# A change to a kernel

A Trainium2 kernel in raw Bass. Each change is traced through the code before it is run; then its result is given, and at the end why.

## The inputs

From the reference program:

~~~python
kernel_name = 'mk_lm_tower_d1_tok_ids1024_r4_df337a'
~~~

The reference program's inputs, by name, type and shape:

~~~text
x: int32 [8, 512]
L0_tok_weight: float32 [8000, 256]
L0_attn_w_aq: float32 [256, 8, 128]
L0_attn_w_ak: float32 [256, 8, 128]
L0_attn_w_av: float32 [256, 8, 128]
L0_attn_w_ao: float32 [8, 128, 256]
L0_ffn_Wr: float32 [256, 8]
L0_ffn_W1: float32 [8, 256, 1024]
L0_ffn_b1: float32 [8, 1024]
L0_ffn_W2: float32 [8, 1024, 256]
L0_ffn_b2: float32 [8, 256]
~~~

## The kernel

This version passes the check below. Parts that the changes do not touch are left out, as marked.

~~~python
import concourse.bass as bass
from concourse import mybir
from concourse.alu_op_type import AluOpType as ALU
from contextlib import ExitStack
F32 = mybir.dt.float32
F32R = mybir.dt.float32r
BF16 = mybir.dt.bfloat16
I32 = mybir.dt.int32
ACT = mybir.ActivationFunctionType
AX = mybir.AxisListType
P = 128
B, T, M = 8, 512, 256
H, D = 8, 128
VOCAB = 8000
N = B * T
TB = T // P
KT = M // P
NB = N // P
E, DI, TOPK = 8, 1024, 1024
# ... lines 20 to 22 left out
ROW_AT = {ib: k for k, (ib, _, _, _) in enumerate(ROWS)}
P_COLS = sum((ib + 1) * P for ib in range(TB))
PT_COL = {0: 0, 1: 512, 2: 896, 3: 1152}
# ... lines 26 to 32 stand in the diff
            return ctx.enter_context(nc.sbuf_tensor(name, shape, dt))
        def sem(name):
            return ctx.enter_context(nc.semaphore(name))
        w_qkv = {k: [sb(f"w{k}_{p}", [P, KT, H * D], F32R) for p in ("hi", "lo")] for k in "qkv"}
# ... lines 37 to 43 left out
        xn = h2
# ... lines 45 to 50 left out
        xT = [sb(f"xT_{p}", [P, KT, T], F32R) for p in ("hi", "lo")]
        q_cos, q_sin = sb("q_cos", [P, T]), sb("q_sin", [P, T])
        k_cos, k_sin = sb("k_cos", [P, T]), sb("k_sin", [P, T])
# ... lines 54 to 59 left out
        row_sum = sb("row_sum", [P, 2, TB])
        row_inv = sb("row_inv", [P, 2, TB])
        pT = [sb(f"pT_{p}", [P, P_COLS], F32R) for p in ("hi", "lo")]
# ... lines 63 to 75 stand in the diff
            if isinstance(count, int) and count <= 0:
                return
            eng.wait_ge(s[name], count)
        def alone(eng):
            eng.sem_inc(s["apart"], 1)
        def batches(eng, body):
            body(0, range(8), lambda h: h >= 0)
            for b in range(1, B - 1):
                body(b, range(8), lambda h: True)
            body(B - 1, range(11), lambda h: h < H)
        wsrc = {k: a[f"w{k}"].rearrange("(t p) n -> p t n", p=P) for k in "qkv"}
        wraw = {k: x2[:, 8 * i:8 * i + 8, :].rearrange("p (t g) m -> p t (g m)", t=KT)
                for i, k in enumerate("qkv")}
        wraw_o = x2[:, 24:32, :]
        out_b = a["out"].rearrange("(b p) m -> p b m", p=P)
        rows_b = a["rows"].rearrange("(b p) m -> p b m", p=P)
        @block.sync
        def _(sp):
            sp.dma_start(ids[:], a["ids"][0]).then_inc(s["ids_in"], 16)
            sp.dma_start(wraw["q"], wsrc["q"]).then_inc(s["wq_in"], 16)
            sp.dma_start(ident[:], a["ident"][:, :]).then_inc(s["tables_in"], 16)
            sp.dma_start(mask_f, a["mask"][:, :]).then_inc(s["tables_in"], 16)
            sp.dma_start(rope_t[:], a["rope"][:, :, :]).then_inc(s["tables_in"], 16)
            sp.wait_ge(s["emb_in"], 16 * TB)
            for k in "kv":
                sp.dma_start(wraw[k], wsrc[k]).then_inc(s[f"w{k}_in"], 16)
            sp.dma_start(wraw_o, a["wo"].rearrange("h d m -> d h m")).then_inc(s["wo_in"], 16)
            sp.dma_start(wr[:], a["wr"].rearrange("(t p) e -> p t e", p=P))\
                .then_inc(s["wr_in"], 16)
            def store_h2(b):
                after(sp, "r_evac", b + 1)
                sp.dma_start(out_b[:, bass.ds(b * TB, TB), :], h2[:]).then_inc(s["h2_out"], 16)
# ... lines 108 to 111 left out
            def body(b, slots, ok):
# ... lines 113 to 116 left out
                sp.dma_start(emb_res[:], emb[:]).then_inc(s["res_in"], 16)
                if len(slots) == H:
                    sp.dma_start(ids[:], a["ids"][b + 1]).then_inc(s["ids_in"], 16)
# ... lines 120 to 124 left out
        def _(pool):
# ... lines 126 to 144 left out
            def rsqrt2(b):
                after(pool, "aggr2_done", b + 1)
                alone(pool)
                nc.gpsimd.tensor_scalar(rstd2[:], mean_var2[:, :, 1], EPS, None, ALU.add)\
                    .then_inc(s["var2_eps"], 1)
                after(pool, "var2_eps", b + 1)
                nc.gpsimd.tensor_tensor(rstd2[:], rstd2[:], neg_half[:], ALU.pow)\
                    .then_inc(s["rstd2_done"], 1)
            def norm(b, h, ks):
                alone(pool)
                for k in ks:
                    ib, _, _, col = ROWS[k]
                    pr = prob[:, h % 2, col:col + (ib + 1) * P]
                    nc.gpsimd.tensor_scalar(pr, pr, row_inv[:, h % 2, k:k + 1], 1.0,
                                            ALU.mult, ALU.mult).then_inc(s["norm_done"], 1)
            def add(b, h, x):
                n = b * H + h
                if x == "q":
                    cos, sin = q_cos, q_sin
                    after(pool, "q_swap", n + 1)
                    nc.gpsimd.tensor_tensor(sin[:], sin[:], rope_t[:, 1, :], ALU.mult)\
                        .then_inc(s["q_sin"], 1)
# ... lines 167 to 170 left out
                nc.gpsimd.tensor_tensor(cos[:], cos[:], sin[:], ALU.add).then_inc(s[f"{x}_add"], 1)
            def low(b, h, x):
# ... lines 173 to 175 left out
                nc.gpsimd.tensor_tensor(out[1][:, h % 2, :], cos[:], out[0][:, h % 2, :].bitcast(F32),
                                        ALU.subtract).then_inc(s[f"{x}_lo"], 1)
# ... lines 178 to 206 left out
        def _(act):
            def hi_of(out, in_, name):
                nc.scalar.activation(out, in_, ACT.Copy).then_inc(s[name], 1)
# ... lines 210 to 232 left out
            def qk_high(b, h, x):
                n = b * H + h
                cos, out = (q_cos, qT) if x == "q" else (k_cos, kT)
# ... lines 236 to 238 left out
            def swap(b, h):
# ... lines 240 to 242 left out
                nc.scalar.activation(q_sin[0:64, :], proj_ps[0][64:128, :], ACT.Copy)
                nc.scalar.activation(q_sin[64:128, :], proj_ps[0][0:64, :], ACT.Copy)\
                    .then_inc(s["q_swap"], 1)
            def v_high(b, h, i):
                t = V_SLOT[h][i]
# ... lines 248 to 253 stand in the diff
            xt(0)
            act.wait_ge(s["wv_in"], 16)
            hi_of(w_qkv["v"][0][:], wraw["v"], "w_hi")
            def body(b, slots, ok):
                for h in slots:
# ... lines 259 to 286 left out
                    if ok(h - 1):
                        exp(b, h - 1, 2)
                    if ok(h - 2):
# ... lines 290 to 296 stand in the diff
                nc.vector.tensor_tensor(out, in_, hi.bitcast(F32), ALU.subtract)\
                    .then_inc(s[name], 1)
            def stats_of(b, blocks):
                after(dve, "emb_in", (b + 1) * 16 * TB)
                for tb in blocks:
                    nc.vector.bn_stats(stats[:, tb, :], emb[:, tb, :]).then_inc(s["stats_done"], 1)
            def aggregate(b):
                after(dve, "stats_done", TB * (b + 1))
                alone(dve)
                for tb in range(TB):
                    last = nc.vector.bn_aggr(mean_var[:, tb, :], stats[:, tb, :])
                last.then_inc(s["aggr_done"], 1)
            def normalise(b):
                after(dve, "rstd_done", b + 1)
                after(dve, "h2_out", 16 * (b - 1))
                after(dve, "xt_tr", KT * b)
                for tb in range(TB):
                    last = nc.vector.tensor_scalar(xn[:, tb, :], emb[:, tb, :], mean_var[:, tb, 0:1],
                                                   rstd[:, tb:tb + 1], ALU.subtract, ALU.mult)
                last.then_inc(s["xn_ready"], 1)
            def xt(b):
                for kt in range(KT):
# ... lines 319 to 326 left out
            def turn_k(b, h):
# ... lines 328 to 333 left out
                nc.vector.tensor_tensor(k_sin[64:128, :], ps[0:64, :], rope_t[64:128, 1, :], ALU.mult)\
                    .then_inc(s["k_rope"], 1)
# ... lines 336 to 341 left out
            def minimum(b, h, k):
# ... lines 343 to 345 left out
                nc.vector.tensor_tensor_reduce(prob[:, h % 2, col:col + w], s_ps[bk][:, pc:pc + w],
# ... lines 347 to 349 left out
                    .then_inc(s["s_min"], 1)
# ... lines 351 to 363 left out
            def stats2_of(b, blocks):
# ... lines 365 to 367 left out
                last.then_inc(s["stats2_done"], 1)
            def aggregate2(b):
# ... lines 370 to 373 left out
                last.then_inc(s["aggr2_done"], 1)
            def normalise2(b, blocks):
# ... lines 376 to 378 left out
                for tb in blocks:
                    nc.vector.tensor_scalar(
                        x2[:, bass.ds(b * TB + tb, 1), :].rearrange("p o m -> p (o m)"),
                        h2[:, tb, :], mean_var2[:, tb, 0:1], rstd2[:, tb:tb + 1],
                        ALU.subtract, ALU.mult).then_inc(s["x2_ready"], 1)
# ... lines 384 to 460 left out
        def _(pe):
# ... lines 462 to 490 left out
            def values(b, h, i):
# ... lines 492 to 494 left out
                products(proj_ps[i][:], [([t[:, kt, jb * P:(jb + 1) * P] for t in xT],
                                          [w[:, kt, g * 512:(g + 1) * 512] for w in w_qkv["v"]])
                                         for kt in range(KT)]).then_inc(s["v_proj"], 1)
# ... lines 498 to 531 left out
            def output(b, h, half):
# ... lines 533 to 539 left out
                for ib in (2 * half, 2 * half + 1):
                    last = products(r_ps[half][:, (ib % 2) * M:(ib % 2 + 1) * M],
                                    [([x[:, ib * P:(ib + 1) * P] for x in oT],
                                      [w[:, hh, :] for w in w_o])],
                                    start=hh == 0 and ib % 2 == 0,
# ... lines 545 to 556 stand in the diff
                        project(b, h, "q")
                        if isinstance(b, int) and b == 0 and h == 0:
                            pe.wait_ge(s["w_lo"], 2)
# ... lines 560 to 565 left out
                    if ok(h - 1):
                        after(pe, "q_lo", n)
                        after(pe, "k_lo", n)
                        after(pe, "s_min", TB * (n - 1))
                        scores(b, h - 1, [0])
                        scores(b, h - 1, [1, 2])
                    if live:
                        if isinstance(b, int) and b == 0 and h == 0:
                            pe.wait_ge(s["w_lo"], 3)
                        for i in range(len(V_SLOT[h])):
# ... lines 576 to 581 stand in the diff
                        after(pe, "norm_done", TB * (n - 2) + 4)
                        turn(b, h - 2, 1)
                    if ok(h - 3):
                        output(b, h - 3, 1)
                    if ok(h - 1):
                        after(pe, "s_min", TB * (n - 1) + 1)
                        scores(b, h - 1, [3])
# ... lines 589 to 600 stand in the diff
            return ctx.enter_context(nc.sbuf_tensor(name, shape, dt))
        def ps(name, shape=(P, 512)):
            return ctx.enter_context(nc.psum_tensor(name, list(shape), F32))
# ... lines 604 to 610 stand in the diff
        expert_i, expert_f = sb("expert_i", [P, E, P // E], I32), sb("expert_f", [P, P])
        own_i, own_f = sb("own_i", [P, 1], I32), sb("own_f", [P, 1])
        x2_flat = x2[:].rearrange("p b m -> p (b m)")
# ... lines 614 to 619 left out
        ITERATIONS = 15
        step_bits = sb("step_bits", [P, ITERATIONS, 3], I32)
# ... lines 622 to 636 left out
        iota_i = sb("iota_i", [P, LIST_A], I32)
        iota32 = sb("iota32", [P, LIST_A], BF16)
        blk_i = sb("blk_i", [P, NB], I32)
        blk_no = sb("blk_no", [P, NB], BF16)
        tok_i = sb("tok_i", [P, 1], I32)
        tok_no = sb("tok_no", [P, 1])
        hot_a = sb("hot_a", [P, NB, LIST_A], BF16)
        hot_b = sb("hot_b", [P, NB, 3, LIST_A], BF16)
        list_tok = sb("list_tok", [LIST_A, LIST_A])
        list_f = sb("list_f", [LIST_A, LIST_A])
        tokens = [sb(f"tokens{e}", [P, CH], I32) for e in range(E)]
        raw1, raw2 = sb("raw1", [P, KT, DI]), sb("raw2", [P, DT, M])
        w1 = [[sb(f"w1_{i}{p}", [P, KT, DI], F32R) for p in ("hi", "lo")] for i in range(2)]
        w2 = [[sb(f"w2_{i}{p}", [P, DT, M], F32R) for p in ("hi", "lo")] for i in range(2)]
        b1_rows = sb("b1_rows", [E * DT, P])
        b1 = sb("b1", [P, E * DT])
        b1_e = [sb(f"b1_e{i}", [P, DT]) for i in range(2)]
        b2 = from_x2(E * M).rearrange("p (e m) -> p e m", m=M)
        got = [from_x2(CH * ROW).rearrange("p (c m) -> p c m", m=ROW) for i in range(2)]
        gate = [sb(f"gate{i}", [P, CH]) for i in range(2)]
        xT = [[sb(f"e_xT{i}{p}", [P, KT, TOPK], F32R) for p in ("hi", "lo")] for i in range(2)]
        hid = sb("hid", [P, 2, HALF])
        hT = [sb(f"hT_{p}", [P, 4, HALF], F32R) for p in ("hi", "lo")]
        y = [sb(f"y{i}", [P, TB, M]) for i in range(2)]
        up_ps = [ps("up0"), ps("up1")]
# ... lines 662 to 672 stand in the diff
        s = {n: ctx.enter_context(nc.semaphore(n)) for n in names} | shared
        block = ctx.enter_context(nc.Block())
        def after(eng, name, count):
            if isinstance(count, int) and count <= 0:
                return
            eng.wait_ge(s[name], count)
        def alone(eng):
            eng.sem_inc(s["e_apart"], 1)
        STEPS = 2 * DT
        RING = 4
        LAG = 2
        def experts(eng, body):
            for e in range(E):
                body(e, e % 2, e + 1 < E, e + 2 < E)
        def wide(x):
            return x.unsqueeze(2).to_broadcast([P, E, NB])
        @block.sync
        def _(sp):
            def load(e):
                after(sp, "w_lo2", 2 * e)
                sp.dma_start(raw1[:], a["w1"][e].rearrange("(t p) n -> p t n", p=P))\
                    .then_inc(s["raw_in"], 16)
                sp.dma_start(raw2[:], a["w2"][e].rearrange("(t p) m -> p t m", p=P))\
                    .then_inc(s["raw_in"], 16)
            sp.dma_start(groups_f[:], a["groups"][:, :, :]).then_inc(s["c_in"], 16)
            sp.dma_start(b1_rows[:], a["b1"].rearrange("e (t p) -> (e t) p", p=P))\
                .then_inc(s["c_in"], 16)
            load(0)
# ... lines 701 to 710 stand in the diff
            experts(sp, lambda e, i, more, more2: load(e + 1) if more else None)
            for half in range(2):
                sp.wait_ge(s[f"added{half}"], 16 * TB * E)
        @block.gpsimd
        def _(pool):
            nc.gpsimd.memset(neg_half[:], -0.5).then_inc(s["r_const"], 1)
            nc.gpsimd.iota(expert_i[:], [[1, E], [0, P // E]], base=0, channel_multiplier=0)\
                .then_inc(s["c_const"], 1)
            nc.gpsimd.iota(tok_i[:], [[1, 1]], base=0, channel_multiplier=1)\
                .then_inc(s["c_const"], 1)
            pool.wait_ge(s["r_const"], 1)
            pool.wait_ge(s["r_aggr"], 1)
            nc.gpsimd.tensor_scalar(rstd[:], mean_var[:, :, 1], EPS, None, ALU.add)\
                .then_inc(s["r_eps"], 1)
            pool.wait_ge(s["r_eps"], 1)
            nc.gpsimd.tensor_tensor(rstd[:], rstd[:], neg_half[:], ALU.pow)\
                .then_inc(s["r_rstd"], 1)
            nc.gpsimd.iota(iota_i[:], [[1, LIST_A]], base=0, channel_multiplier=0)\
                .then_inc(s["c_const"], 1)
            nc.gpsimd.iota(blk_i[:], [[1, NB]], base=0, channel_multiplier=0)\
                .then_inc(s["c_const"], 1)
            nc.gpsimd.memset(all_ones[:], 1.0).then_inc(s["c_const"], 1)
            nc.gpsimd.memset(least[:], 0).then_inc(s["c_const"], 1)
            for r in range(ITERATIONS):
# ... lines 735 to 740 stand in the diff
                after(pool, "gate_ready", e - 1)
                alone(pool)
                for c in range(CH):
                    pool.indirect_dma_start(got[i][:, c, :], None, a["rows"][:, :],
                                            bass.IndirectOffsetOnAxis(tokens[e][:, c:c + 1], 0))\
                        .then_inc(s[f"rows_in{c // TB}{i}"], 16)
            def add(e, i, half):
                u = 2 * e + half
# ... lines 749 to 751 left out
                for c in range(TB):
                    nc.gpsimd.tensor_scalar(y[half][:, c, :], y[half][:, c, :],
                                            gate[i][:, TB * half + c:TB * half + c + 1], 1.0,
                                            ALU.mult, ALU.mult).then_inc(s["y_gated"], 1)
                if half == 0:
                    for k in range(2):
                        after(pool, f"added{k}", 16 * TB * e)
                for c in range(TB):
                    after(pool, "y_gated", TB * u + c + 1)
                    alone(pool)
                    pool.indirect_dma_start(a["out"][:, :],
                                            bass.IndirectOffsetOnAxis(
                                                tokens[e][:, TB * half + c:TB * half + c + 1], 0),
                                            y[half][:, c, :], None, compute_op=ALU.add)\
                        .then_inc(s[f"added{half}"], 16)
            pool.wait_ge(s["score_out"], 16)
            pool.wait_ge(s["h2_out"], 16 * B)
            pool.wait_ge(s["x2_out"], 16 * B)
            gather(0, 0)
            gather(1, 1)
            def body(e, i, more, more2):
                if e > 0:
                    add(e - 1, 1 - i, 1)
                if more2:
                    gather(e + 2, i)
                add(e, i, 0)
            experts(pool, body)
            add(E - 1, 1, 1)
        @block.vector
        def _(dve):
            step = [0]
            def chained(ins):
# ... lines 784 to 854 stand in the diff
                dve.wait_ge(s["s_step"], 4 * r + 1)
                nc.vector.tensor_tensor(cand[:], step_bits[:, r, :], least[:].to_broadcast([P, 3]),
                                        ALU.bitwise_or).then_inc(s["s_step"], 1)
                dve.wait_ge(s["s_step"], 4 * r + 2)
                with nc.allow_low_precision(reason="counts up to 256 are exact in bfloat16"):
                    for k in range(3):
                        last = nc.vector.tensor_scalar(hits[:, k, :], scoreT[:],
                                                       cand[:, k:k + 1].bitcast(F32), None,
                                                       ALU.is_ge, ALU.add,
# ... lines 864 to 866 left out
                nc.vector.tensor_scalar(enough[:], l_ps[:, 0:3], float(TOPK), None, ALU.is_ge, ALU.add,
                                        accum_out=steps[:]).then_inc(s["s_step"], 1)
                dve.wait_ge(s["s_step"], 4 * r + 3)
                nc.vector.tensor_scalar(steps_i[:], steps[:], float(1 << (28 - 2 * r)), None, ALU.mult)\
# ... lines 871 to 874 left out
            dve.wait_ge(s["s_step"], 4 * ITERATIONS + 1)
            dve.wait_ge(s["x2_out"], 16 * B)
# ... lines 877 to 887 left out
            dve.wait_ge(s["totalled"], ITERATIONS + 1)
            chained(nc.vector.tensor_scalar(need[:], l_ps[:, 0:1], -1.0, float(TOPK),
                                            ALU.mult, ALU.add))
            mark(equal, ALU.is_equal).then_inc(s["marked"], 1)
# ... lines 892 to 899 left out
            nc.vector.scalar_tensor_tensor(flat_rank, chosen, -4.0 * TOPK, flat_rank,
                                           ALU.mult, ALU.add).then_inc(s["marked"], 1)
# ... lines 902 to 910 left out
            def one_hots(e):
# ... lines 912 to 922 left out
                nc.vector.tensor_tensor(hot_b[:, :, 2, :], hot_b[:, :, 0, :],
                                        blk_no[:].unsqueeze(2).to_broadcast([P, NB, LIST_A]),
                                        ALU.mult).then_inc(s["hot_ready"], 1)
            def write_list(e, i):
                after(dve, "listed", e + 1)
                nc.vector.tensor_copy(list_tok[:], l_ps[0:LIST_A, 0:LIST_A]).then_inc(s["l_chain"], 1)
# ... lines 929 to 941 left out
            def split_weights(e, i, which):
                raw, w = ((raw1, w1), (raw2, w2))[which]
                after(dve, "w_hi2", 2 * (e - 1) + which + 1)
                low(w[i][1][:], raw[:], w[i][0][:], "w_lo2")
            def first_bias(e, i):
                after(dve, "b1_ready", e + 1)
                after(dve, "h_hi", STEPS * (e - 1))
                nc.vector.tensor_scalar(b1_e[i][:], b1[:, bass.ds(e * DT, DT)], 1.0, None, ALU.mult)\
                    .then_inc(s["b1_ready"], 1)
            def gates(e, i):
# ... lines 952 to 954 left out
                nc.vector.tensor_scalar(gate[i][:],
                                        got[i][:, :, bass.ds(e + M, 1)].rearrange("p c o -> p (c o)"),
                                        1.0, None, ALU.mult).then_inc(s["gate_ready"], 1)
            def xt_low(e, i, f):
                g, kt = divmod(f, 2)
# ... lines 960 to 1009 left out
            results(E - 1, 1)
        @block.scalar
        def _(act):
            def hi_of(out, in_, name):
                nc.scalar.activation(out, in_, ACT.Copy).then_inc(s[name], 1)
            def split_weights(e, i, which):
                raw, w = ((raw1, w1), (raw2, w2))[which]
                after(act, "raw_in", 32 * (e + 1))
                after(act, "down_done", STEPS * (e - 1))
                hi_of(w[i][0][:], raw[:], "w_hi2")
            def xt_high(e, i, f):
                g, kt = divmod(f, 2)
                after(act, "e_xt_tr", 4 * e + f + 1)
                after(act, "up_done", STEPS * (e - 1))
                hi_of(xT[i][0][:, kt, g * HALF:(g + 1) * HALF], x_ps[:], "e_xt_hi")
            def first_high(which, half):
                raw, w = ((raw1, w1), (raw2, w2))[which]
                n = (KT, DT)[which] // 2
# ... lines 1028 to 1051 stand in the diff
                after(act, "b1_ready", e + 2)
                for t in range(STEPS):
                    k = e * STEPS + t
# ... lines 1055 to 1058 left out
                    bias = b1_e[i][:, t % DT:t % DT + 1]
                    after(act, "up_done", k + 1)
                    after(act, "h_lo", k - 1)
                    nc.scalar.activation(hid[:, t % 2, :], up_ps[t % 2][:], ACT.Gelu, bias=bias)
                    after(act, "down_done", k - (RING - 1))
                    nc.scalar.activation(hT[0][:, t % RING, :], up_ps[t % 2][:], ACT.Gelu,
# ... lines 1065 to 1070 left out
        def _(pe):
            PARTS = [(0, 0), (0, 1), (1, 0)]
            def turn_score():
                for c in range(2):
                    last = nc.tensor.transpose(x_ps[:, c * P:(c + 1) * P],
                                               score[:].rearrange("p e (b c) -> p c (e b)", c=2)[:, c, :],
                                               ident[:])
                last.then_inc(s["turned"], 1)
# ... lines 1079 to 1119 stand in the diff
                pe.wait_ge(s["counted"], r + 1)
                total(0, 3).then_inc(s["totalled"], 1)
            pe.wait_ge(s["counted"], ITERATIONS + 1)
            total(0, 1).then_inc(s["totalled"], 1)
            for k in range(2):
                pe.wait_ge(s["marked"], k + 1)
                total(1, 1).then_inc(s["ranked"], 1)
            pe.wait_ge(s["marked"], 3)
            for c in range(2):
                last = nc.tensor.transpose(x_ps[:, c * P:(c + 1) * P], rank[:, c, :], ident[:])
            last.then_inc(s["turned"], 1)
            def write_list(e):
                after(pe, "hot_ready", e + 1)
                after(pe, "tok_ready", e)
                for t in range(NB):
                    last = nc.tensor.matmul(l_ps[0:LIST_A, 0:2 * LIST_A], hot_a[:, t, :],
                                            hot_b[:, t, 1:3, :].rearrange("p k b -> p (k b)"),
                                            start=t == 0, stop=t == NB - 1)
                last.then_inc(s["listed"], 1)
            def turn(e, i, f):
                g, kt = divmod(f, 2)
# ... lines 1141 to 1146 left out
            def up(e, i, t):
                k = e * STEPS + t
                half, dt = divmod(t, DT)
# ... lines 1150 to 1157 left out
            def down(e, i, t):
                k = e * STEPS + t
                half, dt = divmod(t, DT)
# ... lines 1161 to 1175 left out
            def body(e, i, more, more2):
                for t in range(STEPS):
                    if t == 0:
                        after(pe, "e_xt_lo", 4 * e + 2)
                        after(pe, "w_lo2", 2 * e + 2)
                    if t == DT:
# ... lines 1182 to 1194 left out
            for t in range(LAG):
                down(E - 1, 1, STEPS + t - LAG)
def build(nc, a):
    ctx = ExitStack()
    with ctx:
        def sb(name, shape):
# ... lines 1201 to 1212 stand in the diff
    import concourse.bacc as bacc
    from concourse.bass_utils import run_bass_kernel_spmd
    half = D // 2
    freqs = np.power(np.float32(10000.0), -np.arange(half, dtype=np.float32) / np.float32(half))
# ... lines 1217 to 1221 left out
    same = i[None, :] // NB == i[:, None] // NB
    arrays = {
        "ids": np.ascontiguousarray(x.reshape(B, TB, P).transpose(0, 2, 1)),
# ... lines 1225 to 1227 left out
        "wr": L0_ffn_Wr, "w1": L0_ffn_W1, "b1": L0_ffn_b1, "w2": L0_ffn_W2, "b2": L0_ffn_b2,
        "rope": rope.astype(np.float32), "ident": np.eye(P, dtype=np.float32),
        "mask": np.where(later, np.float32(1e30), np.float32(0)),
        "groups": np.stack([same, same & later], 1).astype(np.float32),
# ... lines 1232 to 1237 left out
    a["rows"] = nc.dram_tensor("routed_rows", (N, ROW), F32, kind="Internal").ap()
# ... lines 1239 to 1241 left out
~~~

## The check

Each version is built for the chip and then run in the instruction-level simulator with its race detector on. The run must end, and the outputs must be finite and agree with the reference within bounds. A version can fail by a data race, a semaphore race, a deadlock, NaN or inf, wrong values, a read of memory that it has not written, or a refusal by the build. The simulator fills memory that was never written with NaN and refuses most reads of bytes that still belong to an earlier tile.

## Change 1, to the kernel above

~~~diff
--- before.py
+++ after.py
@@ -26,7 +26,8 @@
 T_FILLS = [([(2, 2), (2, 3), (3, 3)], 896), ([(0, 0), (0, 1), (0, 2), (0, 3)], 0),
            ([(1, 1), (1, 2), (1, 3)], 512)]
 V_SLOT = {0: [0, 1], 1: [2], 2: [3], 3: [4], 4: [5], 5: [6], 6: [7], 7: []}
-def build_attention(nc, a, ident, h2, x2, wr, shared):
+EARLY = 3
+def build_attention(nc, a, ident, h2, x2, wr, logit, shared):
     ctx = ExitStack()
     with ctx:
         def sb(name, shape, dt=F32):
@@ -63,13 +64,14 @@
         oT = [sb(f"oT_{p}", [P, T], F32R) for p in ("hi", "lo")]
         bank = [ctx.enter_context(nc.psum_tensor(f"bank{i}", [P, 512], F32)) for i in range(8)]
         proj_ps, s_ps, r_ps = bank[0:2], bank[2:4], bank[6:8]
+        early_xT = [(q_cos, q_sin), (k_cos, k_sin)]
         o_ps, t_ps = bank[4], [bank[5], bank[4], bank[5]]
         names = """wq_in wk_in wv_in wo_in tables_in mask_ready w_hi w_lo consts
             ids_in emb_in res_in stats_done aggr_done var_eps rstd_done xn_ready xt_tr xt_hi xt_lo
             q_proj k_proj v_proj q_mul q_swap q_sin k_rope q_add k_add q_hi k_hi q_lo k_lo v_hi v_lo
             s_done s_min exp_done inv_done norm_done t_done t_hi t_lo o_done o_hi o_lo
             out_done r_evac
-            stats2_done aggr2_done var2_eps rstd2_done apart""".split()
+            stats2_done aggr2_done var2_eps rstd2_done early_tr early_copy early_logits early_out apart""".split()
         s = {n: sem(n) for n in names} | shared
         block = ctx.enter_context(nc.Block())
         def after(eng, name, count):
@@ -248,6 +250,13 @@
                 after(act, "v_proj", 2 * TB * b + t + 1)
                 after(act, "o_done", (b - 1) * H + 4 * (t // TB) + 4)
                 hi_of(v[0][:, t, :], proj_ps[i][:], "v_hi")
+            def early_copies(g):
+                after(act, "q_lo" if g % 2 == 0 else "k_lo", B * H)
+                after(act, "early_logits", g - 1)
+                for kt in range(KT):
+                    act.wait_ge(s["early_tr"], KT * g + kt + 1)
+                    nc.scalar.activation(early_xT[g % 2][kt][:], proj_ps[kt][:], ACT.Copy)\
+                        .then_inc(s["early_copy"], 1)
             for k in "qk":
                 act.wait_ge(s[f"w{k}_in"], 16)
                 hi_of(w_qkv[k][0][:], wraw[k], "w_hi")
@@ -290,7 +299,12 @@
                         t_high(b, h - 2, 2)
                     if ok(h - 1):
                         exp(b, h - 1, 3)
+                    if h >= H:
+                        early_copies(h - H)
             batches(act, body)
+            act.wait_ge(s["early_logits"], EARLY)
+            nc.scalar.activation(logit[:, 0:TB * EARLY, :].rearrange("p b e -> p (b e)"),
+                                 s_ps[0][:, 0:TB * EARLY * E], ACT.Copy).then_inc(s["early_out"], 1)
         @block.vector
         def _(dve):
             def low_of(out, in_, hi, name):
@@ -545,12 +559,37 @@
                                     stop=hh == H - 1 and ib % 2 == 1)
                 if half:
                     last.then_inc(s["out_done"], 1)
+            def early_turn(g):
+                pe.wait_ge(s["x2_ready"], TB * (g + 1))
+                for kt in range(KT):
+                    if g == 0:
+                        after(pe, "k_rope" if kt else "q_swap", B * H)
+                    else:
+                        pe.wait_ge(s["early_copy"], KT * (g - 1) + kt + 1)
+                    for tb in range(TB):
+                        last = nc.tensor.transpose(proj_ps[kt][:, tb * P:(tb + 1) * P],
+                                                   x2[:, TB * g + tb, kt * P:(kt + 1) * P], ident[:])
+                    last.then_inc(s["early_tr"], 1)
+            def early_logits(g):
+                if g == 0:
+                    after(pe, "s_min", TB * B * H)
+                    pe.wait_ge(s["wr_in"], 16)
+                pe.wait_ge(s["early_copy"], KT * (g + 1))
+                for tb in range(TB):
+                    o = (TB * g + tb) * E
+                    for kt in range(KT):
+                        last = nc.tensor.matmul(s_ps[0][:, o:o + E],
+                                                early_xT[g % 2][kt][:, tb * P:(tb + 1) * P],
+                                                wr[:, kt, :], start=kt == 0, stop=kt == KT - 1)
+                last.then_inc(s["early_logits"], 1)
             pe.wait_ge(s["tables_in"], 48)
             xt(0)
             def body(b, slots, ok):
                 for h in slots:
                     n = b * H + h
                     live = ok(h) and h < H
+                    if h >= H:
+                        early_turn(h - H)
                     if live:
                         if isinstance(b, int) and b == 0 and h == 0:
                             pe.wait_ge(s["w_lo"], 1)
@@ -576,6 +615,8 @@
                             values(b, h, i)
                     if len(slots) == H and h == 7:
                         xt(b + 1)
+                    if h > H:
+                        early_logits(h - H - 1)
                     if ok(h - 3):
                         output(b, h - 3, 0)
                     if ok(h - 2):
@@ -589,12 +630,13 @@
                     if ok(h - 2):
                         turn(b, h - 2, 2)
             batches(pe, body)
+            early_logits(EARLY - 1)
 LIST_A = 32
 CH = TOPK // P
 HALF = 512
 DT = DI // P
 ROW = M + E
-def build_middle(nc, a, ident, h2, x2, wr, score, score_rows, shared):
+def build_middle(nc, a, ident, h2, x2, wr, logit, score, score_rows, shared):
     ctx = ExitStack()
     with ctx:
         def sb(name, shape, dt=F32):
@@ -604,7 +646,6 @@
         NG = NB // TB
         EB = NB // 16
         top, total_e = sb("r_top", [P, NB]), sb("r_total", [P, NB])
-        logit = sb("r_logit", [P, NB, E])
         stats, mean_var = sb("r_stats", [P, TB, 6]), sb("r_mean_var", [P, TB, 2])
         rstd, neg_half = sb("r_rstd", [P, TB]), sb("r_neg_half", [P, TB])
         groups_f, groups = sb("groups_f", [P, 2, P]), sb("groups", [P, 2, P], BF16)
@@ -662,11 +703,9 @@
         y_ps = [[ps("y00"), ps("y01")], [ps("y10"), ps("y11")]]
         x_ps, l_ps = ps("x_ps"), ps("l_ps")
         r_xT = [y[i][:].rearrange("p (k t) m -> p k (t m)", k=KT) for i in range(2)]
-        r_lT = [hid[0:E, i, :] for i in range(2)]
         r_x_ps = y_ps
-        r_lT_ps = [up_ps[i][0:E, :] for i in range(2)]
-        r_l_ps = l_ps[:, 0:NB * E].rearrange("p (b e) -> p b e", e=E)
-        names = """r_tr r_copy0 r_copy1 r_logitsT r_lT r_logits_done r_step r_exp r_score r_const r_aggr r_eps
+        r_l_ps = {g: up_ps[0] if g == NG - 1 else l_ps for g in range(EARLY, NG)}
+        names = """r_tr r_copy r_logits_done r_sub r_exp r_score r_const r_aggr r_eps
             r_rstd c_in b2_in c_const c_step c_groups s_step counted totalled marked ranked turned b1_tr b1_ready
             w_hi0 raw_in w_hi2 w_lo2 up_done down_done h_hi h_lo e_xt_tr e_xt_hi e_xt_lo hot_ready listed
             tok_ready rows_in00 rows_in01 rows_in10 rows_in11 gate_ready y_b2 y_gated added0 added1 l_chain e_apart""".split()
@@ -701,10 +740,10 @@
             sp.wait_ge(s["x2_ready"], NB)
             sp.dma_start(a["rows"].rearrange("(b p) m -> p b m", p=P)[:, NB - TB:NB, 0:M],
                          x2[:, NB - TB:NB, :]).then_inc(s["x2_out"], 16)
-            sp.wait_ge(s["r_score"], 2)
+            sp.wait_ge(s["r_score"], 6)
             sp.dma_start(a["rows"].rearrange("(b p) m -> p b m", p=P)[:, :, M:ROW],
                          score_rows[:]).then_inc(s["score_out"], 16)
-            sp.wait_ge(s["r_tr"], 2 * NG)
+            sp.wait_ge(s["r_tr"], KT * (NG - EARLY))
             sp.wait_ge(s["x2_out"], 16 * B)
             sp.dma_start(b2, a["b2"].rearrange("(o e) m -> o e m", o=1).to_broadcast([P, E, M]))\
                 .then_inc(s["b2_in"], 16)
@@ -735,6 +774,14 @@
                 for k in range(3):
                     nc.gpsimd.memset(step_bits[:, r, k:k + 1], (k + 1) << (28 - 2 * r))\
                         .then_inc(s["c_const"], 1)
+            for which, (raw, w) in enumerate(((raw1, w1), (raw2, w2))):
+                n = (KT, DT)[which] // 2
+                for half in range(2):
+                    rows = slice(half * n, (half + 1) * n)
+                    pool.wait_ge(s["w_hi0"], 2 * which + half + 1)
+                    last = nc.gpsimd.tensor_tensor(w[0][1][:, rows, :], raw[:, rows, :],
+                                                   w[0][0][:, rows, :].bitcast(F32), ALU.subtract)
+                last.then_inc(s["w_lo2"], 1)
             def gather(e, i):
                 after(pool, "tok_ready", e + 1)
                 after(pool, "e_xt_tr", 4 * (e - 1))
@@ -784,71 +831,61 @@
                 step[0] += 1
                 ins.then_inc(s["c_step"], 1)
                 dve.wait_ge(s["c_step"], step[0])
-            def copy_half(g):
-                dve.wait_ge(s["r_tr"], 2 * g + 2)
-                if g >= 2:
-                    dve.wait_ge(s["r_logitsT"], g - 1)
-                nc.vector.tensor_copy(r_xT[g % 2][:, 1, :], r_x_ps[g % 2][1][:])\
-                    .then_inc(s["r_copy1"], 1)
-            def first_low(which, half):
-                raw, w = ((raw1, w1), (raw2, w2))[which]
-                n = (KT, DT)[which] // 2
-                rows = slice(half * n, (half + 1) * n)
-                dve.wait_ge(s["w_hi0"], 2 * which + half + 1)
-                last = nc.vector.tensor_tensor(w[0][1][:, rows, :], raw[:, rows, :],
-                                               w[0][0][:, rows, :].bitcast(F32), ALU.subtract)
-                if half:
-                    last.then_inc(s["w_lo2"], 1)
+            def soften(part, b0, b1, src):
+                n = b1 - b0
+                def wide(x):
+                    return x[:, b0:b1].unsqueeze(2).to_broadcast([P, n, E])
+                chained(nc.vector.tensor_reduce(top[:, b0:b1], src, AX.X, ALU.max))
+                nc.vector.tensor_tensor(logit[:, b0:b1, :], src, wide(top), ALU.subtract)\
+                    .then_inc(s["r_sub"], 1)
+            def weights(part, b0, b1):
+                n = b1 - b0
+                total = total_e[:, b0:b1]
+                dve.wait_ge(s["r_exp"], part + 1)
+                chained(nc.vector.tensor_reduce(total, logit[:, b0:b1, :], AX.X, ALU.add))
+                chained(nc.vector.reciprocal(total, total))
+                each = total.unsqueeze(2).to_broadcast([P, n, E])
+                nc.vector.tensor_tensor(score[:, :, b0:b1].rearrange("p e b -> p b e"),
+                                        logit[:, b0:b1, :], each, ALU.mult).then_inc(s["r_score"], 1)
+                nc.vector.tensor_tensor(score_rows[:, b0:b1, :], logit[:, b0:b1, :], each, ALU.mult)\
+                    .then_inc(s["r_score"], 1)
+            def logits(b0, b1):
+                return r_l_ps[b0 // TB][:, b0 * E:b1 * E].rearrange("p (b e) -> p b e", e=E)
             for tb in range(TB):
                 last = nc.vector.bn_stats(stats[:, tb, :], h2[:, tb, :])
             chained(last)
             for tb in range(TB):
                 last = nc.vector.bn_aggr(mean_var[:, tb, :], stats[:, tb, :])
             last.then_inc(s["r_aggr"], 1)
-            for g in range(2):
-                copy_half(g)
+            soften(0, 0, TB * EARLY, logit[:, 0:TB * EARLY, :])
             dve.wait_ge(s["r_rstd"], 1)
             for tb in range(TB):
                 nc.vector.tensor_scalar(x2[:, NB - TB + tb, :], h2[:, tb, :], mean_var[:, tb, 0:1],
                                         rstd[:, tb:tb + 1], ALU.subtract, ALU.mult)\
                     .then_inc(s["x2_ready"], 1)
-            for g in range(2, NG):
-                copy_half(g)
-                if g == 2:
-                    dve.wait_ge(s["c_in"], 32)
-                    dve.wait_ge(s["c_const"], 2)
-                    nc.vector.tensor_scalar(own_i[:], tok_i[:], 4, None, ALU.logical_shift_right)
-                    nc.vector.tensor_copy(tok_no[:], tok_i[:])
-                    chained(nc.vector.tensor_copy(expert_f[:],
-                                                  expert_i[:].rearrange("p e j -> p (e j)")))
-                    chained(nc.vector.tensor_copy(own_f[:], own_i[:]))
-                    chained(nc.vector.tensor_scalar(expert_f[:], expert_f[:], own_f[:, 0:1], None,
-                                                    ALU.is_equal))
-                    nc.vector.tensor_copy(groups[:, 0, :], expert_f[:])
-                    nc.vector.tensor_tensor(groups[:, 1, :], expert_f[:], groups_f[:, 1, :], ALU.mult)\
-                        .then_inc(s["c_groups"], 1)
-                if g == 3:
-                    dve.wait_ge(s["b1_tr"], 1)
-                    nc.vector.tensor_copy(b1[:], x_ps[:, 0:E * DT]).then_inc(s["b1_ready"], 1)
-                if g == 4:
-                    dve.wait_ge(s["c_const"], 6 + 3 * ITERATIONS)
-                    nc.vector.tensor_copy(iota32[:], iota_i[:])
-                    chained(nc.vector.tensor_copy(blk_no[:], blk_i[:]))
-                if g >= 4:
-                    first_low((g - 4) // 2, g % 2)
-            dve.wait_ge(s["r_logits_done"], NG)
-            chained(nc.vector.tensor_reduce(top[:], r_l_ps, AX.X, ALU.max))
-            nc.vector.tensor_tensor(logit[:], r_l_ps, top[:].unsqueeze(2).to_broadcast([P, NB, E]),
-                                    ALU.subtract).then_inc(s["r_exp"], 1)
-            dve.wait_ge(s["r_exp"], 2)
-            chained(nc.vector.tensor_reduce(total_e[:], logit[:], AX.X, ALU.add))
-            chained(nc.vector.reciprocal(total_e[:], total_e[:]))
-            nc.vector.tensor_tensor(score[:].rearrange("p e b -> p b e"), logit[:],
-                                    total_e[:].unsqueeze(2).to_broadcast([P, NB, E]), ALU.mult)\
-                .then_inc(s["r_score"], 1)
-            nc.vector.tensor_tensor(score_rows[:], logit[:],
-                                    total_e[:].unsqueeze(2).to_broadcast([P, NB, E]), ALU.mult)\
-                .then_inc(s["r_score"], 1)
+            weights(0, 0, TB * EARLY)
+            dve.wait_ge(s["c_in"], 32)
+            dve.wait_ge(s["c_const"], 2)
+            nc.vector.tensor_scalar(own_i[:], tok_i[:], 4, None, ALU.logical_shift_right)
+            nc.vector.tensor_copy(tok_no[:], tok_i[:])
+            chained(nc.vector.tensor_copy(expert_f[:], expert_i[:].rearrange("p e j -> p (e j)")))
+            chained(nc.vector.tensor_copy(own_f[:], own_i[:]))
+            chained(nc.vector.tensor_scalar(expert_f[:], expert_f[:], own_f[:, 0:1], None,
+                                            ALU.is_equal))
+            nc.vector.tensor_copy(groups[:, 0, :], expert_f[:])
+            nc.vector.tensor_tensor(groups[:, 1, :], expert_f[:], groups_f[:, 1, :], ALU.mult)\
+                .then_inc(s["c_groups"], 1)
+            dve.wait_ge(s["b1_tr"], 1)
+            nc.vector.tensor_copy(b1[:], x_ps[:, 0:E * DT]).then_inc(s["b1_ready"], 1)
+            dve.wait_ge(s["c_const"], 6 + 3 * ITERATIONS)
+            nc.vector.tensor_copy(iota32[:], iota_i[:])
+            chained(nc.vector.tensor_copy(blk_no[:], blk_i[:]))
+            dve.wait_ge(s["r_logits_done"], NG - 1 - EARLY)
+            soften(1, TB * EARLY, NB - TB, logits(TB * EARLY, NB - TB))
+            weights(1, TB * EARLY, NB - TB)
+            dve.wait_ge(s["r_logits_done"], NG - EARLY)
+            soften(2, NB - TB, NB, logits(NB - TB, NB))
+            weights(2, NB - TB, NB)
             dve.wait_ge(s["turned"], 1)
             nc.vector.tensor_copy(scoreT[:], x_ps[:, 0:2 * P]).then_inc(s["s_step"], 1)
             for r in range(ITERATIONS):
@@ -1028,24 +1065,23 @@
                 rows = slice(half * n, (half + 1) * n)
                 act.wait_ge(s["raw_in"], 32)
                 hi_of(w[0][0][:, rows, :], raw[:, rows, :], "w_hi0")
-            for g in range(NG + 1):
-                if g < NG:
-                    act.wait_ge(s["r_tr"], 2 * g + 1)
-                    if g >= 2:
-                        act.wait_ge(s["r_logitsT"], g - 1)
-                    nc.scalar.activation(r_xT[g % 2][:, 0, :], r_x_ps[g % 2][0][:], ACT.Copy)\
-                        .then_inc(s["r_copy0"], 1)
-                if g >= 1:
-                    u = g - 1
-                    act.wait_ge(s["r_logitsT"], u + 1)
-                    if u >= 2:
-                        act.wait_ge(s["r_logits_done"], u - 1)
-                    nc.scalar.activation(r_lT[u % 2], r_lT_ps[u % 2], ACT.Copy)\
-                        .then_inc(s["r_lT"], 1)
-                if 3 <= g < 7:
-                    first_high((g - 3) // 2, (g - 3) % 2)
-            act.wait_ge(s["r_exp"], 1)
-            nc.scalar.activation(logit[:], logit[:], ACT.Exp).then_inc(s["r_exp"], 1)
+            def exps(part, b0, b1):
+                act.wait_ge(s["r_sub"], part + 1)
+                nc.scalar.activation(logit[:, b0:b1, :], logit[:, b0:b1, :], ACT.Exp)\
+                    .then_inc(s["r_exp"], 1)
+            for u in range(NG - EARLY):
+                for kt in range(KT):
+                    act.wait_ge(s["r_tr"], KT * u + kt + 1)
+                    after(act, "r_logits_done", u - 1)
+                    nc.scalar.activation(r_xT[u % 2][:, kt, :], r_x_ps[u % 2][kt][:], ACT.Copy)\
+                        .then_inc(s["r_copy"], 1)
+                if u == 0:
+                    exps(0, 0, TB * EARLY)
+            exps(1, TB * EARLY, NB - TB)
+            exps(2, NB - TB, NB)
+            for which in range(2):
+                for half in range(2):
+                    first_high(which, half)
             for f in range(2):
                 xt_high(0, 0, f)
             def body(e, i, more, more2):
@@ -1079,41 +1115,32 @@
             def total(which, n):
                 return nc.tensor.matmul(l_ps[:, 0:n], groups[:, which, :], count_bf[:, 0:n],
                                         start=True, stop=True)
-            pe.wait_ge(s["wr_in"], 16)
-            for g in range(NG + 2):
+            for u in range(NG - EARLY + 1):
+                g = u + EARLY
                 if g < NG:
                     pe.wait_ge(s["x2_ready"], TB * (g + 1))
                     for kt in range(KT):
-                        if g >= 2:
-                            pe.wait_ge(s[f"r_copy{kt}"], g - 1)
+                        after(pe, "r_copy", KT * (u - 2) + kt + 1 if u >= 2 else 0)
                         for tb in range(TB):
-                            last = nc.tensor.transpose(r_x_ps[g % 2][kt][:, tb * P:(tb + 1) * P],
+                            last = nc.tensor.transpose(r_x_ps[u % 2][kt][:, tb * P:(tb + 1) * P],
                                                        x2[:, TB * g + tb, kt * P:(kt + 1) * P],
                                                        ident[:])
                         last.then_inc(s["r_tr"], 1)
-                if 1 <= g <= NG:
-                    u = g - 1
-                    if u >= 2:
-                        pe.wait_ge(s["r_lT"], u - 1)
-                    for kt in range(KT):
-                        pe.wait_ge(s[f"r_copy{kt}"], u + 1)
-                        last = nc.tensor.matmul(r_lT_ps[u % 2], wr[:, kt, :], r_xT[u % 2][:, kt, :],
-                                                start=kt == 0, stop=kt == KT - 1)
-                    last.then_inc(s["r_logitsT"], 1)
-                if g >= 2:
-                    u = g - 2
-                    pe.wait_ge(s["r_lT"], u + 1)
+                if u >= 1:
+                    pe.wait_ge(s["r_copy"], KT * u)
                     for tb in range(TB):
-                        last = nc.tensor.transpose(r_l_ps[:, TB * u + tb, :],
-                                                   r_lT[u % 2][:, tb * P:(tb + 1) * P],
-                                                   ident[0:E, 0:E])
+                        o = (TB * (g - 1) + tb) * E
+                        for kt in range(KT):
+                            last = nc.tensor.matmul(r_l_ps[g - 1][:, o:o + E],
+                                                    r_xT[(u - 1) % 2][:, kt, tb * P:(tb + 1) * P],
+                                                    wr[:, kt, :], start=kt == 0, stop=kt == KT - 1)
                     last.then_inc(s["r_logits_done"], 1)
-                if g == 3:
+                if u == 1:
                     pe.wait_ge(s["c_in"], 32)
                     nc.tensor.transpose(x_ps[:, 0:E * DT], b1_rows[:], ident[0:E * DT, 0:E * DT])\
                         .then_inc(s["b1_tr"], 1)
             pe.wait_ge(s["b1_ready"], 1)
-            pe.wait_ge(s["r_score"], 1)
+            pe.wait_ge(s["r_score"], 5)
             turn_score()
             pe.wait_ge(s["c_groups"], 1)
             for r in range(ITERATIONS):
@@ -1201,12 +1228,13 @@
             return ctx.enter_context(nc.sbuf_tensor(name, shape, F32))
         score, score_rows = sb("score", [P, E, NB]), sb("score_rows", [P, NB, E])
         ident = sb("ident", [P, P])
+        logit = sb("logit", [P, NB, E])
         shared = {n: ctx.enter_context(nc.semaphore(n))
                   for n in "wr_in x2_ready h2_out x2_out score_out".split()}
         with (nc.sbuf_tensor("x2", [P, NB, M], F32) as x2, nc.sbuf_tensor("h2", [P, TB, M], F32) as h2,
               nc.sbuf_tensor("wr", [P, KT, E], F32) as wr):
-            build_attention(nc, a, ident, h2, x2, wr, shared)
-            build_middle(nc, a, ident, h2, x2, wr, score, score_rows, shared)
+            build_attention(nc, a, ident, h2, x2, wr, logit, shared)
+            build_middle(nc, a, ident, h2, x2, wr, logit, score, score_rows, shared)
 def kernel(x, L0_tok_weight, L0_attn_w_aq, L0_attn_w_ak, L0_attn_w_av, L0_attn_w_ao,
            L0_ffn_Wr, L0_ffn_W1, L0_ffn_b1, L0_ffn_W2, L0_ffn_b2):
     import numpy as np
~~~

### Trace

1. Hunks in order.
- `EARLY = 3`; `logit` becomes a parameter of `build_attention`.
- `early_xT` aliases q_cos/q_sin and k_cos/k_sin; four new semaphores.
- ACT: `early_copies(g)` from proj_ps (banks 0, 1), called in slots 8 to 10 of the last batch, then a copy of s_ps[0] (bank 2) into `logit`.
- PE: `early_turn(g)` into proj_ps and `early_logits(g)` into s_ps[0].
- Middle: `r_logit` goes, r_lT in `hid` goes, `r_l_ps` is l_ps for groups 3 to 6 and up_ps[0] for group 7; `r_copy` and `r_sub` replace older names.
- SP: waits become r_score 6 and r_tr 10.
- Pool: takes over the low halves of the first weights (w_lo2).
- DVE: `copy_half` and `first_low` go; softmax in three parts.
- ACT: r_copy loop, `exps`, then `first_high`.
- PE: loop over u = 0..5; the wr_in wait goes here; r_score wait is 5.
- `build`: `logit` allocated outside both phases.

2. Shapes of the early logits. `early_xT[g % 2][kt][:, tb*P:(tb+1)*P]` is [128, 128], `wr[:, kt, :]` is [128, 8], output [128, 8], all fp32 from SBUF into PSUM. Column o = (4g+tb)*8: g=0 gives 0..31, g=2 ends at 96. ACT reads 0:96 and writes logit blocks 0..11, 96 values. Each kt=0 matmul starts a group that kt=1 closes at once. A later start in the bank clears bits and not data, as the Trainium skill's PSUM page states, so finished columns survive.

3. Can `early_turn(0)` overwrite proj_ps while head 63 is still read? kt=0 waits q_swap 64, kt=1 waits k_rope 64. V_SLOT[7] is empty, slot 6 uses only i=0, and the q projection of slot 7 reused that bank. `xt(b + 1)` needs len(slots) == 8, absent in the 11-slot batch. DVE also reads the q projection for q_mul; whether `swap` waits on q_mul is in lines 240 to 242, left out. Two engines reading one bank must be ordered somehow, and the name order puts q_mul first, but the printed lines do not prove it. This stays a small open risk.

4. Are q_cos, q_sin, k_cos and k_sin free? g=0 and g=2 wait q_lo 64: pool's `low` reads cos after its add has read sin, so both are finished. g=1 waits k_lo 64. ACT's own high copy is earlier on ACT and feeds `low`. For g=2, `after(act, "early_logits", 1)` protects pair 0 from the PE reads of g=0.

5. Run the last batch for deadlock. PE slot 8: early_turn(0) gives early_tr 1, 2 (x2_ready 4 is long past). ACT at the end of slot 8: early_copy 1, 2. PE slot 9: early_turn(1) waits early_copy 1 then 2, gives early_tr 4; early_logits(0) waits s_min 256, wr_in and early_copy 2. Head 7's scores were all issued in slot 8, so s_min can reach 4*64. ACT end of slot 9: early_copy 4. PE slot 10: early_turn(2) waits 3, 4; early_logits(1) waits 4. ACT end of slot 10: early_logits 1 is present, early_copy reaches 6. PE then runs early_logits(2), and ACT's final wait of 3 is met. No cycle in the printed lines; ACT's slot bodies are partly left out, but they serve the slot's own heads.

6. Does s_ps[0] collide? `scores` stops after slot 8, and s_min 256 says DVE has finished the bank. ACT reads it only after early_logits 3, PE's last write there.

7. x2 sources: early_turn(2) needs x2_ready 12, blocks 8..11, written by `normalise2` in the early batches. Only DVE increments it with 4 per batch.

8. Who orders ACT's `logit` copy before `soften(0, ...)` on DVE in the next phase? early_out is never waited. The phases are separate `nc.Block()`s, and the middle's tensors occupy attention's freed SBUF and PSUM, with first writes such as pool's `memset(neg_half[:])` that have no wait at all. That reuse is only sound if the block's end joins the engines after completion. An engine write therefore is covered. The removed wr_in wait concerns a DMA, and PE itself already waited for it in early_logits(0).

9. Space. `logit` adds 32*8*4 = 1024 bytes to attention; in the middle it only moves. The attention total cannot be formed, since several allocations are left out. It looks large, so a refusal remains possible.

10. Middle PE/ACT loop. u=0: g=3, x2_ready 16, r_tr 2; ACT copies give r_copy 2, then exps(0). u=1: g=4 into y_ps[1], r_tr 4; logits of group 3 need r_copy 2, giving r_logits_done 1; the b1 transpose follows. u=2: transposes wait r_copy 1, 2 before y_ps[0] is rewritten; ACT's u=2 copy waits r_logits_done 1 before r_xT[0] is overwritten. u=4: g=7 needs x2_ready 32 and r_copy 5, 6; ACT waits r_logits_done 3. u=5: only logits of group 7, r_copy 10, r_logits_done 5. r_tr ends at 10, matching SP's wait before b2 is laid over x2.

11. Banks on the DVE side. soften(1) waits r_logits_done 4: groups 3..6 at l_ps columns 96:224 are complete, and group 7 goes to up_ps[0] columns 224:256, a different bank. 12//4 = 3 picks l_ps, 28//4 = 7 picks up_ps[0]. soften(2) waits 5. soften(1) and soften(2) each have one PSUM input. Later PE writes to l_ps come after r_score 5, and up_ps[0] likewise. y_ps was drained by r_copy 10.

12. Softmax semaphores. r_sub 1, 2, 3 by DVE only; exps wait part+1; r_exp 1, 2, 3. `chained` separates reduce, reciprocal and multiply. r_score sequence: score, rows, score, rows, score, rows; PE's 5 is the last score write, SP's 6 the last rows write. Blocks 0..11, 12..27, 28..31 cover 32.

13. Could DVE, ACT and pool wait on each other? DVE reaches weights(0) after writing x2 blocks 28..31; r_exp 1 needs only PE u=0. c_const 51 and r_rstd come before pool's new loop. Pool then waits w_hi0 1, which ACT gives after exps(2), needing r_sub 3 from DVE, needing nothing later from pool. b1_tr comes in PE u=1. Gathers follow the loop, and first_high needs only raw_in 32. Closed.

14. The moved low halves. Pool reads raw and hi, writes w[0][1], SBUF only; r and f32r outputs already appear in pool's `low`. Half 0 has no increment, but each Q7 core takes instructions in turn and half 1 completes only when all cores signal, per the skill's GPSIMD page. w_lo2 gets 1, 2 from pool and later values from DVE: DVE's first waits w_hi2 1, ACT needs raw_in 64, and SP's load(1) waits w_lo2 2. The two writers are thus ordered, and no wait has two possible causes.

15. Weighing. No certain fault appears. The riskiest new access is PE's transposes into proj_ps at slot 8, closed by `after(pe, "k_rope" if kt else "q_swap", B * H)` provided q_mul precedes q_swap; next is the cross-phase read of `logit`, closed by the end of the block. The forecast is a pass, with a PSUM race as the main alternative.

Verdict before the run: it passes the check (chance of passing: 83 in 100).

### Result

The version passed the check.

## Why change 1 passed

A near version failed with a data race:

~~~text
PsumBankConflict: PSUM bank conflict (core 0): DVE READ(l_ps) and the earlier PE WRITE(l_ps) both use PSUM bank 7, partitions 0-31, and nothing orders them: the earlier instruction is PE instruction #4289 and engine DVE is only synchronized with PE instructions through #4281.
Prior Instruction I-13925 :  PE Matmult out=[dt.float32@l_ps_set+248:[[512, 128], [1, 8]]] in=[dt.float32@wr_set+8:[[16, 128], [1, 8]], dt.float32@y0_set+896:[[1024, 128], [1, 128]]] start_tensor_calc=False stop_tensor_calc=True tile_size=(128, 128) tile_position=(0, 0)  update:S[r_logits_done]++1
[cut]
~~~

From that version to this one:

~~~diff
--- before.py
+++ after.py
@@ -705,5 +705,5 @@
         r_xT = [y[i][:].rearrange("p (k t) m -> p k (t m)", k=KT) for i in range(2)]
         r_x_ps = y_ps
-        r_l_ps = l_ps[:, 0:NB * E].rearrange("p (b e) -> p b e", e=E)
+        r_l_ps = {g: up_ps[0] if g == NG - 1 else l_ps for g in range(EARLY, NG)}
         names = """r_tr r_copy r_logits_done r_sub r_exp r_score r_const r_aggr r_eps
             r_rstd c_in b2_in c_const c_step c_groups s_step counted totalled marked ranked turned b1_tr b1_ready
@@ -851,5 +851,5 @@
                     .then_inc(s["r_score"], 1)
             def logits(b0, b1):
-                return l_ps[:, b0 * E:b1 * E].rearrange("p (b e) -> p b e", e=E)
+                return r_l_ps[b0 // TB][:, b0 * E:b1 * E].rearrange("p (b e) -> p b e", e=E)
             for tb in range(TB):
                 last = nc.vector.bn_stats(stats[:, tb, :], h2[:, tb, :])
@@ -1132,5 +1132,5 @@
                         o = (TB * (g - 1) + tb) * E
                         for kt in range(KT):
-                            last = nc.tensor.matmul(l_ps[:, o:o + E],
+                            last = nc.tensor.matmul(r_l_ps[g - 1][:, o:o + E],
                                                     r_xT[(u - 1) % 2][:, kt, tb * P:(tb + 1) * P],
                                                     wr[:, kt, :], start=kt == 0, stop=kt == KT - 1)
~~~

The delicate place is the middle router. DVE starts `soften(1, TB * EARLY, NB - TB, ...)` once r_logits_done is 4, while PE may still be issuing the group 7 logits. The wait covers groups 3 to 6 and says nothing about group 7.

The line that keeps it right is `r_l_ps = {g: up_ps[0] if g == NG - 1 else l_ps ...}`. DVE reads l_ps columns 96 to 223, while PE's group 7 goes to columns 224 to 255 of up_ps[0], another bank. `soften(2, ...)` reads that bank only after r_logits_done is 5.

The near version kept every group in l_ps. Its message names the PE write at l_ps+248, which is (28 + 3) * 8, the last block of group 7. DVE was synchronized through #4281 and the write is #4289: 8 instructions, exactly the four blocks times KT = 2 of group 7. The DVE read is likely the reduce in soften(1), or the subtract after it.

The columns are disjoint, so the rule that decides is per bank. The message states it, and the Trainium skill's PSUM page says two engines on one bank and quadrant collide even at disjoint columns.

The trace in hindsight. The forecast was right. Step 11 decided it: l_ps columns 96:224 for groups 3 to 6, up_ps[0] columns 224:256 for group 7, with waits of 4 and 5. It saw that the bank differs, though step 15 ranked other accesses as riskier.

Step 3 rested on left-out lines for whether q_mul precedes q_swap, and step 8 inferred that the end of a block joins the engines before `logit` is read. The pass shows that the checker found no unordered access at either place, and it closes step 9's doubt about space. It does not show which line orders them, and settles nothing about the chip.

To carry over. When one accumulating loop is split so that a reader starts on the finished groups while PE writes the next, check that the unfinished group lies in another PSUM bank; disjoint columns of one bank are not enough.
